# A change to a kernel

A Trainium2 kernel in raw Bass. Each change is traced through the code before it is run; then its result is given, and at the end why.

## The inputs

From the reference program:

~~~python
kernel_name = 'mk_hybrid_d1_jaxref_r8_73b810'
~~~

The reference program's inputs, by name, type and shape:

~~~text
L0_attn_a_x: float32 [8, 512, 128]
L0_attn_a_in_proj_w: float32 [4, 384, 128]
L0_attn_a_in_proj_b: float32 [4, 384]
L0_attn_a_out_proj_w: float32 [4, 128, 128]
L0_attn_a_out_proj_b: float32 [4, 128]
L0_attn_a_ffn1_w: float32 [4, 512, 128]
L0_attn_a_ffn1_b: float32 [4, 512]
L0_attn_a_ffn2_w: float32 [4, 128, 512]
L0_attn_a_ffn2_b: float32 [4, 128]
L0_attn_a_ln1_w: float32 [4, 128]
L0_attn_a_ln1_b: float32 [4, 128]
L0_attn_a_ln2_w: float32 [4, 128]
L0_attn_a_ln2_b: float32 [4, 128]
L0_attn_a_final_w: float32 [128]
L0_attn_a_final_b: float32 [128]
L0_attn_b_W_q: float32 [128, 128]
L0_attn_b_W_k: float32 [128, 128]
L0_attn_b_W_v: float32 [128, 128]
L0_attn_b_W_o: float32 [128, 128]
L0_ffn_centroids: float32 [8, 128]
L0_ffn_Wp: float32 [128, 128]
L0_ffn_bp: float32 [128]
L0_ffn_W1: float32 [8, 128, 512]
L0_ffn_b1: float32 [8, 512]
L0_ffn_W2: float32 [8, 512, 128]
L0_ffn_b2: float32 [8, 128]
~~~

## The kernel

This version passes the check below. Parts that the changes do not touch are left out, as marked.

~~~python
import math
from contextlib import ExitStack
import numpy as np
import concourse.bass as bass
from concourse import mybir
F32 = mybir.dt.float32
BF16 = mybir.dt.bfloat16
ALU = mybir.AluOpType
ACT = mybir.ActivationFunctionType
AX = mybir.AxisListType
P = 128
D = 128
T = 512
TT = T // P
JOBS = 8
H, HD = 16, 8
LAYERS = 4
FT = 4
E = 8
EPS = 1e-5
NEG = -3.0e38
SHIFT = 24.0
N_CONST = 22
ONES_PAIR = float(np.array([0x3F803F80], np.uint32).view(np.float32)[0])
NPART = 3
ROW_ALIBI = NPART * NPART * HD
N_ALIBI = 12
ROW_MAX = 96
ROWS = ROW_MAX + NPART
LOADS = 2 * NPART
PAIRS = H // 2
QUADS = H // 4
CPP = 5
CHUNKS = PAIRS * CPP
CPQ = 2 * CPP
HCOLS = 1536
PCOLS = 1280
SKEW = 2 * CPP
AP_QKV, AP_BV, AP_COL, AP_N = 0, 384, 512, 516
FP_W1, FP_W2, FP_B2, FP_WO, FP_BO, FP_COL, FP_N = 0, 512, 1024, 1152, 1280, 1408, 1414
BP_N = 6 * D
MP_C, MP_WP, MP_BP, MP_B1, MP_N = 0, 8, 136, 137, 137 + 32
STREAMS = (6, 2)
GROUPS = len(STREAMS)
TILE = 256
CAPS = tuple(n * T for n in STREAMS)
GTILES = tuple((2 * n + E * (TILE - 1)) // TILE for n in CAPS)
GROWS = tuple(E * n + (k - 2 * n // TILE) * TILE for n, k in zip(CAPS, GTILES))
GBASE = (0, GROWS[0])
ETILES = sum(GTILES)
WN = 2 * FT * P + FT + D
DEEP = 6
CLEAR = N_ALIBI * H * T // D
CLEARS = -(-sum(GROWS) // CLEAR)
TAIL_LEAD, TAIL_RATE = 4, 1.5
HEAD_LAG, HEAD_RATE = 8, 3.3
def _plain(eng):
    eng.get_value_cache().nocache = True
def hybrid_kernel(nc, x, apack, fpack, final, bpack, mpack, b2e, w1e, w2e,
                  alibi, rope, out, part_scr):
    ctx = ExitStack()
    with ctx:
        def sb(name, shape, dt=F32):
            return ctx.enter_context(nc.sbuf_tensor(name, shape, dt))
        def sem(name):
            return ctx.enter_context(nc.semaphore(name))
        xs = sb("xs", [P, JOBS * TT, D])
        ident = sb("ident", [P, P])
        ident_b = sb("ident_b", [P, P], BF16)
        mask_a = sb("mask_a", [P, P], BF16)
        mask_b = sb("mask_b", [P, P], BF16)
        half = sb("half", [P, TT])
        mhalf = sb("mhalf", [P, TT])
        ones = sb("ones", [P, 1])
        ap_sb = sb("ap_sb", [P, AP_N])
        fp_sb = sb("fp_sb", [P, FP_N])
        fin_sb = sb("fin_sb", [P, 2 * D])
        bp_sb = sb("bp_sb", [P, BP_N])
        mp_sb = sb("mp_sb", [P, MP_B1])
        bqs = sb("bqs", [P, 1])
        mshift = sb("mshift", [P, 1])
        stats = sb("stats", [P, TT, 6])
        mv = sb("mv", [P, TT, 2])
        veps = sb("veps", [P, TT])
        rstd = sb("rstd", [P, TT])
        xn = sb("xn", [P, TT, D])
        xnT = sb("xnT", [P, T])
        xnT2 = sb("xnT2", [P, T])
        qk = sb("qk", [P, 2, T])
        resid = sb("resid", [P, 2, T])
        rtmp = sb("rtmp", [P, 2, T])
        parts = sb("parts", [P, 2, NPART, T], BF16)
        QS = [sb(f"QS{i}", [P, H, T], BF16) for i in range(2)]
        KS = [sb(f"KS{i}", [P, H, T], BF16) for i in range(2)]
        V = [sb(f"V{i}", [P, TT, H, HD + 1]) for i in range(4)]
        big = sb("big", [P, 12288])
        Pq = [big[:, n * 4 * HCOLS:(n + 1) * 4 * HCOLS].rearrange("p (h c) -> p h c", h=4) for n in range(2)]
        WX = WN + 2 * D
        pack = [big[:, WX * n:WX * n + WN] for n in range(DEEP)]
        W1 = [pack[n][:, 0:FT * P] for n in range(DEEP)]
        W2 = [pack[n][:, FT * P:2 * FT * P].rearrange("p (f d) -> p f d", f=FT) for n in range(DEEP)]
        B1 = [pack[n][:, 2 * FT * P:2 * FT * P + FT] for n in range(DEEP)]
        B2 = [pack[n][:, WN - D:WN] for n in range(DEEP)]
        xrows = [big[:, WX * n + WN:WX * (n + 1)].rearrange("p (h d) -> p h d", h=2) for n in range(DEEP)]
        rest = big[:, WX * DEEP:]
        yrows = [rest[:, 2 * D * n:2 * D * (n + 1)].rearrange("p (h d) -> p h d", h=2) for n in range(3)]
        xcols = [rest[:, 768 + TILE * n:768 + TILE * (n + 1)] for n in range(2)]
        hT = [rest[:, 1280 + FT * TILE * n:1280 + FT * TILE * (n + 1)].rearrange("p (f t) -> p f t", f=FT) for n in range(2)]
        fhT = sb("fhT", [P, FT, T])
        ones_square = fhT[:, 0, 0:P]
        rope_sb = fhT
        mx = sb("mx", [P, H, 10])
        mneg = sb("mneg", [P, TT, H])
        mres = sb("mres", [P, TT, H])
        mparts = sb("mparts", [P, TT, P], BF16)
        mT = sb("mT", [NPART * H, T], BF16)
        spare = sb("spare", [P, 4])
        OT = sb("OT", [P, QUADS, T])
        rl = sb("rl", [P, H])
        attn = sb("attn", [P, TT, D])
        attnT = sb("attnT", [P, T])
        xload = rtmp[:, 0, :].rearrange("p (t d) -> p t d", t=TT)
        xpT, sqT = xnT2[:], (rtmp[:, 1, :], ap_sb[:, 0:T])
        cproj = sb("cproj", [P, E])
        cn = sb("cn", [P, 3, E])
        R = sb("R", [P, TT, E + 1])
        s4 = sb("s4", [P, 12, TT])
        s8 = sb("s8", [P, 10, TT, E])
        xnR = sb("xnR", [P, 2, TT, D])
        rstats = sb("rstats", [P, TT, 6])
        rmv = sb("rmv", [P, TT, 2])
        rveps = sb("rveps", [P, TT])
        rrstd = sb("rrstd", [P, TT])
        ones_b = sb("ones_b", [P, P], BF16)
        lower_b = sb("lower_b", [P, P], BF16)
        iota_e = sb("iota_e", [P, TT, E])
        row0 = sb("row0", [P, GROUPS, TT, E])
        iota_m = sb("iota_m", [P, E, CAPS[0] // TILE])
        iota_t = sb("iota_t", [P, GTILES[0]])
        before = sb("before", [P, E + 1, E])
        sel_b = sb("sel_b", [P, TT, E], BF16)
        selsum = sb("selsum", [P, E])
        selsum_b = sb("selsum_b", [P, 2, E], BF16)
        wts = sb("wts", [P, JOBS, 2, TT])
        slotf = sb("slotf", [P, 2, TT])
        chosen = sb("chosen", [P, 4, TT, E])
        picks = sb("picks", [P, 4, TT])
        slots = sb("slots", [P, JOBS, 2 * TT], mybir.dt.uint32)
        tab = sb("tab", [P, 4, GTILES[0]])
        table = [sb(f"table{n}", [P, 2, GTILES[n]], mybir.dt.int32) for n in range(GROUPS)]
        yg = [fp_sb[:, 0:2 * T].rearrange("p (k d) -> p k d", k=2 * TT), xnR[:].rearrange("p n t d -> p (n t) d")]
        x_rows = nc.dram_tensor("x_rows", [sum(GROWS), D], F32, kind="Internal").ap()
        e_pack = nc.dram_tensor("e_pack", [E, P, WN], F32, kind="Internal").ap()
        y_rows = nc.dram_tensor("y_rows", [sum(GROWS), D], F32, kind="Internal").ap()
        bank = [ctx.enter_context(nc.psum_tensor(f"bank{i}", [P, T], F32)) for i in range(8)]
        bankA, bankB = bank[0:3], bank[3:5]
        bankPV, bankF, bankR = bank[5], bank[6], bank[7]
        mT_ps = bankF[:, 0:T // 2].bitcast(BF16)
        bankY = bank[3]
        bankX, bankH = [bank[0], bank[4]], [bank[1:3], [bankPV, bankR]]
        bankT = [bankF, bankR]
        bankG = [bankF, bankR, bankF, bankR]
        const_done = sem("const_done")
        const_zero = sem("const_zero")
        pv_clear = sem("pv_clear")
        load_const = sem("load_const")
        alibi_loaded = [sem(f"alibi_loaded{n}") for n in range(2)]
        alibi_cleared = sem("alibi_cleared")
        x_loaded = [sem(f"x_loaded{n}") for n in range(2)]
        xr_loaded = sem("xr_loaded")
        rope_loaded = sem("rope_loaded")
        fln_step = sem("fln_step")
        frstd_ready = sem("frstd_ready")
        fxn_ready = sem("fxn_ready")
        fxt_ready = sem("fxt_ready")
        fxnT_ready = sem("fxnT_ready")
        apack_loaded = sem("apack_loaded")
        fpack_loaded = sem("fpack_loaded")
        bqs_ready = sem("bqs_ready")
        ln_step = sem("ln_step")
        rstd_ready = sem("rstd_ready")
        xn_ready = sem("xn_ready")
        xt_ready = sem("xt_ready")
        xnT_ready = sem("xnT_ready")
        fin_step = sem("fin_step")
        proj_ready = sem("proj_ready")
        qk_ready = sem("qk_ready")
        rproj_ready = sem("rproj_ready")
        rproj_used = sem("rproj_used")
        v_ready = sem("v_ready")
        p1_ready = sem("p1_ready")
        p2_ready = sem("p2_ready")
        r1_ready = sem("r1_ready")
        p3_ready = sem("p3_ready")
        parts_stored = sem("parts_stored")
        stack_loaded = [sem(f"stack_loaded{g}") for g in range(QUADS)]
        a_ready = sem("a_ready")
        a_used = sem("a_used")
        max_step = sem("max_step")
        mparts_ready = sem("mparts_ready")
        mT_made = sem("mT_made")
        mT_ready = sem("mT_ready")
        m_loaded = sem("m_loaded")
        b_ready = sem("b_ready")
        exp_done = sem("exp_done")
        future_cleared = sem("future_cleared")
        pv_done = sem("pv_done")
        ot_done = sem("ot_done")
        otT_ready = sem("otT_ready")
        norm_step = sem("norm_step")
        norm_done = sem("norm_done")
        attnT_made = sem("attnT_made")
        attnT_ready = sem("attnT_ready")
        o_ready = sem("o_ready")
        x_added = sem("x_added")
        h_ready = sem("h_ready")
        gelu_done = sem("gelu_done")
        y_ready = sem("y_ready")
        f_added = sem("f_added")
        table_ready = sem("table_ready")
        e_packed = sem("e_packed")
        w_loaded = [sem(f"w_loaded{n}") for n in range(DEEP)]
        ex_ready = sem("ex_ready")
        exT_ready = sem("exT_ready")
        eh_ready = sem("eh_ready")
        egelu_done = sem("egelu_done")
        ey_ready = sem("ey_ready")
        ey_added = sem("ey_added")
        y_stored = [sem(f"y_stored{n}") for n in range(3)]
        y_gathered = [sem(f"y_gathered{n}") for n in range(2)]
        combine_step = sem("combine_step")
        combined = sem("combined")
        rln_step = sem("rln_step")
        rrstd_ready = sem("rrstd_ready")
        rfin_step = sem("rfin_step")
        rxn_ready = sem("rxn_ready")
        rxt_made = sem("rxt_made")
        rxnT_ready = sem("rxnT_ready")
        sel_ready = sem("sel_ready")
        rank_made = sem("rank_made")
        slot_step = sem("slot_step")
        slots_ready = sem("slots_ready")
        x_scattered = [sem(f"x_scattered{n}") for n in range(2)]
        x_cleared = sem("x_cleared")
        table_step = sem("table_step")
        c_made = sem("c_made")
        c_step = sem("c_step")
        cproj_step = sem("cproj_step")
        cproj_pow = sem("cproj_pow")
        cproj_ready = sem("cproj_ready")
        xp_ready = sem("xp_ready")
        xpT_ready = sem("xpT_ready")
        r_ready = sem("r_ready")
        pick_step = sem("pick_step")
        sum_step = sem("sum_step")
        weight_step = sem("weight_step")
# ... lines 257 to 261 left out
            def __init__(self, eng, s, n, each, k=0):
                self.eng, self.s, self.base, self.each, self.k = eng, s, n * each, each, k
            def link(self, ins, wait=True):
                ins.then_inc(self.s, 1)
                self.k += 1
                assert self.k <= self.each
                if wait:
                    self.eng.wait_ge(self.s, self.base + self.k)
            def end(self):
                assert self.k == self.each, (self.k, self.each)
        def tiles(buf, J):
            if isinstance(J, int):
                return buf[:, J * TT:(J + 1) * TT, :]
            return buf[:, bass.ds(J * TT, TT), :]
        def tile1(buf, J, t):
            if isinstance(J, int):
                return buf[:, J * TT + t, :]
            return buf[:, bass.ds(J * TT + t, 1), :].rearrange("p a d -> p (a d)")
        A_CHUNKS = [[(0, 0, 3)], [(0, 0, 2), (0, 384, 0)], [(1, 0, 3)], [(1, 0, 2), (1, 384, 0)],
                    [(0, 0, 1), (1, 256, 1)]]
        B_CHUNKS = [[(0, 0, 0)], [(0, 0, 1), (0, 384, 3)], [(1, 0, 0)], [(1, 0, 1), (1, 384, 3)],
                    [(0, 0, 2), (1, 256, 2)]]
        KT_COL = [0, 512, 1024, 896]
        def position(b, i, pos, jobs, job_a, job_b, extras):
            ja, ca = divmod((i + 1) * CHUNKS + pos + SKEW, CHUNKS)
            for what, rel, at in extras:
                if at == (pos, 0) and 0 <= i + rel < jobs:
                    what(b, i + rel)
            if 0 <= ja < jobs and job_a:
                job_a(b, ja, ca)
            if 0 <= i < jobs and job_b:
                job_b(b, i, pos)
            for what, rel, at in extras:
                if at == (pos, 1) and 0 <= i + rel < jobs:
                    what(b, i + rel)
        def order(encoder, rope, tile, finish):
            for n in range(-2 * CHUNKS, ENC * CHUNKS):
                encoder(n // CHUNKS, n % CHUNKS)
            tiles_order(0, lambda n: encoder(ENC + n // CHUNKS, n % CHUNKS), tile, finish,
                        lambda n: rope(-2 + n // CHUNKS, n % CHUNKS))
            for n in range(JOBS * CHUNKS):
                rope(n // CHUNKS, n % CHUNKS)
            tiles_order(1, lambda n: rope(JOBS + n // CHUNKS, n % CHUNKS), tile, finish, None)
        def tiles_order(round_, tail, tile, finish, head):
            p = 0
            for h in range(2 * GTILES[0]):
                while p < min(2 * CHUNKS, TAIL_LEAD + TAIL_RATE * h):
                    tail(p)
                    p += 1
                tile(round_, h // 2, h % 2)
            n = 0
            for q in range(2 * GTILES[1]):
                while head and n < HEAD_RATE * (q - HEAD_LAG):
                    head(n)
                    n += 1
# ... lines 317 to 323 left out
        ROPE_EACH = 4
        ENC = LAYERS * JOBS
        CLEARED = ENC - JOBS + 2
        def ln_init(j):
            return [0, 2, 4, 5, 7, 8, 10, 11][j]
        def ln_index(b, j):
            if isinstance(b, int):
                if b == ENC:
                    return LN_B + j
                if j < 4:
                    return [1, 3, 6, 9][j]
            return b + j + JOBS
        LN_B = JOBS + ENC
        XT_B = ENC
        def slot_loads(round_, k):
            return round_ * len(range(k, ETILES, DEEP))
        def first_of_group(S):
            return S % JOBS in (0, STREAMS[0])
        def last_of_group(S):
            return S % JOBS in (STREAMS[0] - 1, JOBS - 1)
        def group(S):
            return GROUPS * (S // JOBS) + (S % JOBS >= STREAMS[0])
        ROUTE = ENC - JOBS
        COMBINE_FROM, COMBINE_EVERY, COMBINE_BESIDE = (7, 4), (6, 5), (1, STREAMS[0])
        COMBINE = {1: (-2, 27), 2: (-1, 8), 3: (-1, 28), 4: (0, 28), 5: (1, 28), 6: (2, 28), 7: (3, 28)}
        GATHER = {1: (-2, 15), 2: (-2, 36), 3: (-1, 16), 4: (0, 20), 5: (1, 20), 6: (2, 20), 7: (3, 20)}
        def gather_buffer(S):
            return 0 if 4 <= S < JOBS else S % 2
        def gathers(S):
            return sum(gather_buffer(n) == gather_buffer(S) for n in range(S + 1))
        def beside(i):
            return i >= GTILES[0]
# ... lines 356 to 358 left out
            def transposes(rows_ready, n, made):
                pe.wait_ge(rows_ready, n + 1)
                for t in range(TT):
                    last = nc.tensor.transpose(bankF[:, t * P:(t + 1) * P], xn[:, t, :], ident[:])
                last.then_inc(made, 1)
            def route_transposes(S):
                pe.wait_ge(rxn_ready, S + 1)
                if S < JOBS:
                    i = ROUTE + S + 2
                    pe.wait_ge(v_ready, min(i + 3, ENC))
                    pe.wait_ge(mT_ready, min(i + 1, ENC))
                    pe.wait_ge(gelu_done, FT * (i - 1))
                for t in range(TT):
                    last = nc.tensor.transpose(bankT[S // JOBS][:, t * P:(t + 1) * P], xnR[:, S % 2, t, :], ident[:])
                last.then_inc(rxt_made, 1)
            def route_project(S):
                pe.wait_ge(rxnT_ready, S + 1)
                mm(bankT[S // JOBS][:], mp_sb[:, MP_WP:MP_WP + D], xnT2[:], start=True, stop=True).then_inc(xp_ready, 1)
            def route_dots(S):
                pe.wait_ge(cproj_ready, 1)
                pe.wait_ge(xpT_ready, 2 * (S + 1))
                bk, sq = bankT[S // JOBS], sqT[S // JOBS]
                for t in range(TT):
                    mm(bk[:, t * 16:t * 16 + E], xpT[:, t * P:(t + 1) * P], cproj[:], start=True, stop=True)
                    last = mm(bk[:, t * 16 + E:t * 16 + E + 1], sq[:, t * P:(t + 1) * P], ones[:, 0:1],
                              start=True, stop=True)
                last.then_inc(r_ready, 1)
# ... lines 386 to 406 left out
                def xt(b, j):
                    if j == 0 and rope_job:
                        pe.wait_ge(slots_ready, JOBS)
                    if j >= 2:
                        pe.wait_ge(mT_ready, b + j - 1)
                    elif j == 1:
                        pe.wait_ge(v_ready, b + 1)
                    transposes(xn_ready, ln_index(b, j), xt_ready)
                def project(b, j, k):
                    if k == 0:
                        pe.wait_ge(xnT_ready, b + j + 1)
                        if j % 4 == 0:
                            pe.wait_ge(apack_loaded, 4 * (b + j) + 16)
                    else:
                        pe.wait_ge(qk_ready, 2 * (b + j) + 1)
                    mm(bankF[:], ap_sb[:, k * D:(k + 1) * D], xnT[:], start=True, stop=True).then_inc(proj_ready, 1)
                def project_rope(b, j, k):
                    if k == 0:
                        pe.wait_ge(xnT_ready, XT_B + j + 1)
                    else:
                        pe.wait_ge(rproj_used, ROPE_EACH * j + k)
                    mm(bankF[:], bp_sb[:, k * D:(k + 1) * D], xnT[:], start=True, stop=True).then_inc(rproj_ready, 1)
                def project_v(b, j):
                    if rope_job:
                        pe.wait_ge(rproj_used, ROPE_EACH * (j + 1))
                        wv = bp_sb[:, 4 * D:5 * D]
                    else:
                        pe.wait_ge(qk_ready, 2 * (b + j) + 2)
                        wv = ap_sb[:, 2 * D:3 * D]
                    for t in range(TT):
                        last = mm(bankF[:, t * D:(t + 1) * D], xnT[:, t * P:(t + 1) * P], wv, start=True, stop=True)
                    last.then_inc(proj_ready, 1)
# ... lines 439 to 506 left out
                def attn_transposes(b, j):
                    pe.wait_ge(norm_done, TT * (b + j + 1))
                    for t in range(TT):
                        last = nc.tensor.transpose(bankR[:, t * P:(t + 1) * P], attn[:, t, :], ident[:])
                    last.then_inc(attnT_made, 1)
                def out_project(b, j):
                    pe.wait_ge(attnT_ready, b + j + 1)
                    if not rope_job and j % 4 == 0:
                        pe.wait_ge(fpack_loaded, 4 * (b + j) + 16)
                    wo = bp_sb[:, 5 * D:6 * D] if rope_job else fp_sb[:, FP_WO:FP_WO + D]
                    for t in range(TT):
                        last = mm(bankR[:, t * D:(t + 1) * D], attnT[:, t * P:(t + 1) * P], wo, start=True, stop=True)
                    last.then_inc(o_ready, 1)
                def max_transposes(b, j):
                    pe.wait_ge(mparts_ready, b + j + 1)
                    if j >= 2 and not rope_job:
                        pe.wait_ge(gelu_done, FT * (b + j - 1))
                    else:
                        pe.wait_ge(v_ready, b + min(j + 1, jobs - 1) + 1)
                    for t in range(TT):
                        last = nc.tensor.transpose(mT_ps[:, t * P:(t + 1) * P],
                                                   mparts[:, t, :], ident_b[:])
                    last.then_inc(mT_made, 1)
                def ffn_xt(b, j):
                    if j > ROUTE:
                        pe.wait_ge(route_step, 18 * (j - ROUTE - 1) + 1)
                    transposes(fxn_ready, b + j, fxt_ready)
                def ffn_up(b, j, ft):
                    if ft == 0:
                        pe.wait_ge(fxnT_ready, b + j + 1)
                    if ft >= 2:
                        pe.wait_ge(gelu_done, FT * (b + j) + ft - 1)
                    mm(bankG[ft][:], fp_sb[:, FP_W1 + ft * P:FP_W1 + (ft + 1) * P], xnT[:],
                       start=True, stop=True).then_inc(h_ready, 1)
# ... lines 541 to 584 left out
            def rows_to_columns(round_, i):
                n = round_ * ETILES + i
                pe.wait_ge(w_loaded[i % DEEP], 2 * 16 * (slot_loads(round_, i % DEEP) + i // DEEP + 1))
                if i == 0:
                    jobs = ENC + round_ * JOBS
                    pe.wait_ge(a_used, CHUNKS * jobs)
                    pe.wait_ge(exp_done, CHUNKS * jobs)
                if n >= 1:
                    pe.wait_ge(exT_ready, n)
                for h in range(2):
                    last = nc.tensor.transpose(bankX[beside(i)][:, h * P:(h + 1) * P], xrows[i % DEEP][:, h, :], ident[:])
                last.then_inc(ex_ready, 1)
# ... lines 597 to 610 left out
            def down(round_, i):
                n = round_ * ETILES + i
                pe.wait_ge(egelu_done, FT * (n + 1))
                if n >= 1:
                    pe.wait_ge(ey_added, n)
                for h in range(2):
                    for ft in range(FT):
                        last = mm(bankY[:, h * D:(h + 1) * D], hT[n % 2][:, ft, h * P:(h + 1) * P],
                                  W2[i % DEEP][:, ft, :], start=(ft == 0), stop=(ft == FT - 1))
                last.then_inc(ey_ready, 1)
            def tile(round_, i, half_tile):
                if half_tile == 0:
                    if i == 0:
                        rows_to_columns(round_, 0)
                    up(round_, i)
                    if i + 1 < ETILES:
                        rows_to_columns(round_, i + 1)
                else:
                    if i >= 1:
                        down(round_, i - 1)
                    if i == ETILES - 1:
                        down(round_, i)
# ... lines 633 to 639 left out
        def _(act):
            A = nc.scalar.activation
            def route_columns(S):
                act.wait_ge(rxt_made, S + 1)
                A(xnT2[:], bankT[S // JOBS][:], ACT.Copy).then_inc(rxnT_ready, 1)
            def route_squares(S):
                act.wait_ge(xp_ready, S + 1)
                bk = bankT[S // JOBS]
                A(xpT, bk[:], ACT.Identity, bias=mp_sb[:, MP_BP:MP_BP + 1]).then_inc(xpT_ready, 1)
                A(sqT[S // JOBS], bk[:], ACT.Square, bias=mp_sb[:, MP_BP:MP_BP + 1]).then_inc(xpT_ready, 1)
            def attention(base, jobs, rope_job):
                def xnt(b, j):
                    act.wait_ge(xt_ready, (XT_B + j if rope_job else b + j) + 1)
                    if not rope_job and j % 4 == 0:
                        act.wait_ge(apack_loaded, 4 * (b + j) + 16)
                    if rope_job:
                        A(xnT[:], bankF[:], ACT.Copy).then_inc(xnT_ready, 1)
                    else:
                        A(xnT[:], bankF[:], ACT.Identity, bias=ap_sb[:, AP_COL + 1:AP_COL + 2],
                          scale=ap_sb[:, AP_COL:AP_COL + 1]).then_inc(xnT_ready, 1)
                def evac_qk(b, j, k):
                    if k == 0 and j % 4 == 0:
                        A(bqs[:], ap_sb[:, AP_COL + 2:AP_COL + 3], ACT.Copy, scale=1.0 / math.sqrt(HD)).then_inc(bqs_ready, 4)
                        act.wait_ge(bqs_ready, b + j + 4)
                    act.wait_ge(proj_ready, 3 * (b + j) + k + 1)
                    if k == 0 and j >= 1:
                        act.wait_ge(p3_ready, 2 * (b + j))
                    if k == 0:
                        A(qk[:, 0, :], bankF[:], ACT.Identity, bias=bqs[:], scale=1.0 / math.sqrt(HD)).then_inc(qk_ready, 1)
                    else:
                        A(qk[:, 1, :], bankF[:], ACT.Identity,
                          bias=ap_sb[:, AP_COL + 3:AP_COL + 4]).then_inc(qk_ready, 1)
# ... lines 672 to 692 left out
                def evac_ot(b, j, g):
                    act.wait_ge(pv_done, QUADS * (b + j) + g + 1)
                    if g == 0 and j > 0:
                        act.wait_ge(otT_ready, TT * (b + j))
                    A(OT[:, g, :], bankPV[:], ACT.Copy).then_inc(ot_done, 1)
                def evac_attn(b, j):
                    act.wait_ge(attnT_made, b + j + 1)
                    A(attnT[:], bankR[:], ACT.Copy).then_inc(attnT_ready, 1)
# ... lines 701 to 707 left out
                def ffn_x(b, j):
                    act.wait_ge(fxt_ready, b + j + 1)
                    A(xnT[:], bankF[:], ACT.Identity, bias=fp_sb[:, FP_COL + 1:FP_COL + 2],
                      scale=fp_sb[:, FP_COL:FP_COL + 1]).then_inc(fxnT_ready, 1)
                def ffn_gelu(b, j):
                    if j >= 1:
                        act.wait_ge(y_ready, b + j)
                    for ft in range(FT):
                        act.wait_ge(h_ready, FT * (b + j) + ft + 1)
                        A(fhT[:, ft, :], bankG[ft][:], ACT.Gelu,
                          bias=fp_sb[:, FP_COL + 2 + ft:FP_COL + 3 + ft]).then_inc(gelu_done, 1)
# ... lines 719 to 730 left out
            def columns(round_, i):
                n = round_ * ETILES + i
                if i == 0:
                    act.wait_ge(pv_done, QUADS * (ENC + round_ * JOBS))
                act.wait_ge(ex_ready, n + 1)
                A(xcols[n % 2], bankX[beside(i)][:, 0:TILE], ACT.Copy).then_inc(exT_ready, 1)
# ... lines 737 to 753 left out
        def _(dve):
            v = nc.vector
            def ln_stats(n, J, steps=ln_step):
                ch = Chain(dve, steps, n, 3)
                for t in range(TT):
                    last = v.bn_stats(stats[:, t, :], tile1(xs, J, t))
                ch.link(last)
                v.tensor_copy(spare[:, 0:1], half[:, 0:1])
                for t in range(TT):
                    last = v.bn_aggr(mv[:, t, :], stats[:, t, :])
                ch.link(last)
                ch.link(v.tensor_scalar(veps[:], mv[:, :, 1], EPS, None, ALU.add), wait=False)
                ch.end()
            def ln_apply(n, J, power=rstd_ready, done=xn_ready, in_place=False):
                dve.wait_ge(power, n + 1)
                for t in range(TT):
                    row = tile1(xs, J, t)
                    last = v.tensor_scalar(row if in_place else xn[:, t, :], row, mv[:, t, 0:1], rstd[:, t:t + 1],
                                           ALU.subtract, ALU.mult)
                last.then_inc(done, 1)
            def route_stats(n, M):
                ch = Chain(dve, rln_step, n, 3)
                for t in range(TT):
                    last = v.bn_stats(rstats[:, t, :], xs[:, M * TT + t, :])
                ch.link(last)
                for t in range(TT):
                    last = v.bn_aggr(rmv[:, t, :], rstats[:, t, :])
                ch.link(last)
                ch.link(v.tensor_scalar(rveps[:], rmv[:, :, 1], EPS, None, ALU.add), wait=False)
                ch.end()
            def final_apply(M):
                dve.wait_ge(rrstd_ready, 2 * M + 1)
                for t in range(TT):
                    row = xs[:, M * TT + t, :]
                    last = v.tensor_scalar(row, row, rmv[:, t, 0:1], rrstd[:, t:t + 1], ALU.subtract, ALU.mult)
                last.then_inc(rfin_step, 1)
            def expert_apply(S, n):
                M = S % JOBS
                dve.wait_ge(rrstd_ready, n + 1)
                if S >= 2:
                    dve.wait_ge(x_scattered[S % 2], 16 * 2 * TT * (S // 2))
                if S >= JOBS and M < 2:
                    dve.wait_ge(combined, 4)
                for t in range(TT):
                    last = v.tensor_scalar(xnR[:, S % 2, t, :], xs[:, M * TT + t, :], rmv[:, t, 0:1], rrstd[:, t:t + 1],
                                           ALU.subtract, ALU.mult)
                last.then_inc(rxn_ready, 1)
            n2, nrm, sc, xn2, omx, mn, t1_, t2_, ra, rb, i1, i2 = (s4[:, i, :] for i in range(12))
            dot, t1, a, ap1, ss, am1, oh1, oh2, den, pick = (s8[:, i, :, :] for i in range(10))
            def b8(x):
                return x.unsqueeze(2).broadcast_to([P, TT, E])
            def row8(x):
                return x.unsqueeze(1).broadcast_to([P, TT, E])
            def distances(S):
                ch = Chain(dve, route_step, S, 18)
                dve.wait_ge(r_ready, S + 1)
                bk = bankT[S // JOBS]
                ch.link(v.tensor_copy(R[:], bk[:, 0:64].rearrange("p (t c) -> p t c", t=TT)[:, :, 0:E + 1]))
                ch.link(v.tensor_copy(n2, R[:, :, E]), wait=False)
# ... lines 813 to 838 left out
            def first_least(ch, x, least, index, one_hot):
                ch.link(v.tensor_reduce(least, x, axis=AX.X, op=ALU.min))
                ch.link(v.tensor_tensor(pick, x, b8(least), ALU.is_equal))
                ch.link(v.tensor_tensor(pick, pick, iota_e[:], ALU.mult))
                ch.link(v.tensor_reduce(index, pick, axis=AX.X, op=ALU.min))
                ch.link(v.tensor_tensor(one_hot, iota_e[:], b8(index), ALU.is_equal))
            def nearest(S):
                ch = Chain(dve, pick_step, S, 15)
                first_least(ch, a, mn, i1, oh1)
                ch.link(v.scalar_tensor_tensor(out=ap1, in0=oh1, scalar=3.0e38, in1=a, op0=ALU.mult, op1=ALU.add))
            def nearest_2(S):
# ... lines 850 to 857 left out
                else:
                    v.tensor_reduce(t1[:, 0, :], sums, axis=AX.X, op=ALU.add).then_inc(sum_step, 1)
                    dve.wait_ge(sum_step, S - S // JOBS * GROUPS - (S % JOBS > STREAMS[0]))
                    ch.link(v.tensor_tensor(selsum[:], selsum[:], t1[:, 0, :], ALU.add))
                v.tensor_copy(selsum_b[:, S % 2, :], selsum[:]).then_inc(sel_ready, 1)
            def picked(S):
                ch = Chain(dve, pick_step, S, 15, 13)
                both = s8[:, 6:8, :, :]
                v.tensor_tensor(chosen[:, 0:2, :, :], both, a.unsqueeze(1).broadcast_to([P, 2, TT, E]), ALU.mult)
                ch.link(v.tensor_tensor(chosen[:, 2:4, :, :], both, ss.unsqueeze(1).broadcast_to([P, 2, TT, E]), ALU.mult))
                ch.link(v.tensor_reduce(picks[:], chosen[:], axis=AX.X, op=ALU.add), wait=False)
                ch.end()
            def weights(S):
                ch = Chain(dve, weight_step, S, 5)
                dve.wait_ge(route_pow, 2 * S + 2)
                ch.link(v.tensor_tensor(picks[:, 0:2, :], picks[:, 0:2, :], picks[:, 2:4, :], ALU.add))
                ch.link(v.reciprocal(ra, picks[:, 1, :]))
                ch.link(v.tensor_tensor(ra, picks[:, 0, :], ra, ALU.mult))
                ch.link(v.tensor_scalar(rb, ra, 1.0, None, ALU.add))
                w1, w2 = wts[:, S % JOBS, 0, :], wts[:, S % JOBS, 1, :]
                ch.link(v.reciprocal(w1, rb))
                v.tensor_tensor(w2, ra, w1, ALU.mult)
                ch.end()
# ... lines 881 to 922 left out
            def route_layernorm(S):
                M = S % JOBS
                if S < JOBS:
                    dve.wait_ge(f_added, 2 * (ROUTE + M + 1))
                    route_stats(2 * M, M)
                else:
                    dve.wait_ge(x_added, 2 * (ENC + M + 1))
                    route_stats(2 * JOBS + M, M)
            def second_layernorm(M):
                dve.wait_ge(rfin_step, 4 * (M + 1))
                route_stats(2 * M + 1, M)
            def route_apply(S):
                expert_apply(S, 2 * S + 1 if S < JOBS else JOBS + S)
            def combine(S):
                M = S % JOBS
# ... lines 938 to 948 left out
            def rope_ln():
                dve.wait_ge(combined, 1)
                ln_stats(ln_index(ENC, 0), 0)
                dve.wait_ge(xt_ready, XT_B)
                dve.wait_ge(fxt_ready, ENC)
                ln_apply(ln_index(ENC, 0), 0)
            def first_layernorms():
                dve.wait_ge(x_loaded[0], 16)
                ln_stats(ln_init(0), 0)
                ln_apply(ln_init(0), 0, in_place=True)
                dve.wait_ge(xn_ready, ln_init(0) + 1)
                ln_stats(ln_index(0, 0), 0)
                ln_apply(ln_index(0, 0), 0)
            def attention(base, jobs, rope_job):
                def stream(b, j):
                    if isinstance(b, int):
                        return j % JOBS
                    return (b + j) & (JOBS - 1)
                def lns(b, j):
                    if rope_job:
                        dve.wait_ge(combined, j + 1)
                    ln_stats(ln_index(b, j), stream(b, j))
                def lna(b, j):
                    if j >= 1:
                        dve.wait_ge(xt_ready, (XT_B if rope_job else b) + j)
                    if j >= 4 and not rope_job:
                        dve.wait_ge(fxt_ready, b + j - 3)
                    ln_apply(ln_index(b, j), stream(b, j))
                def first_ln(b, j, n):
                    k = 2 * j + n
                    if isinstance(b, int) and 0 < k < JOBS:
                        dve.wait_ge(x_loaded[1], 16)
                        ln_stats(ln_init(k), k)
                        ln_apply(ln_init(k), k, in_place=True)
                        dve.wait_ge(xn_ready, ln_init(k) + 1)
                def split1(b, j, k):
                    dve.wait_ge(qk_ready, 2 * (b + j) + k + 1)
                    if j >= 1:
                        dve.wait_ge(parts_stored, 32 * (b + j))
                    v.tensor_copy(parts[:, k, 0, :], qk[:, k, :]).then_inc(p1_ready, 1)
                def split2(b, j, k):
                    dve.wait_ge(r1_ready, 2 * (b + j) + k + 1)
                    v.tensor_copy(parts[:, k, 1, :], resid[:, k, :]).then_inc(p2_ready, 1)
# ... lines 992 to 1006 left out
                def take_v(b, j):
                    dve.wait_ge(proj_ready, (3 * ENC + j + 1) if rope_job else 3 * (b + j) + 3)
                    dst = V[j % 4][:, :, :, 0:HD]
                    src = bankF[:].rearrange("p (t h d) -> p t h d", t=TT, h=H)
                    if j >= 4:
                        dve.wait_ge(pv_done, QUADS * (b + j - 3))
                    if rope_job:
                        v.tensor_copy(dst, src).then_inc(v_ready, 1)
                    else:
                        bias = ap_sb[:, AP_BV:AP_BV + D].rearrange("p (h d) -> p h d", h=H)
                        v.tensor_tensor(dst, src, bias.unsqueeze(1).broadcast_to([P, TT, H, HD]),
                                        ALU.add).then_inc(v_ready, 1)
                def maxima(b, j, c):
                    pair, k = divmod(c, CPP)
                    dve.wait_ge(a_ready, CHUNKS * (b + j) + c + 1)
                    bk = bankA[c % 3]
                    if k < 4:
                        h = 2 * pair + k // 2
                        dst = mx[:, h, 4 * (k % 2):4 * (k % 2) + 4]
                        src = bk[:].rearrange("p (n c) -> p n c", n=4)
                    else:
                        dst = mx[:, 2 * pair:2 * pair + 2, 8:10]
                        src = bk[:].rearrange("p (h n c) -> p h n c", h=2, n=2)
                    v.tensor_reduce(dst, src, axis=AX.X, op=ALU.max).then_inc(a_used, 1)
# ... lines 1031 to 1044 left out
                def evac_max(b, j):
                    dve.wait_ge(mT_made, b + j + 1)
                    if j >= 1:
                        dve.wait_ge(m_loaded, 48 * (b + j))
                    v.tensor_copy(mT[:], mT_ps[0:NPART * H, :]).then_inc(mT_ready, 1)
                def normalise(b, j, t):
                    dve.wait_ge(otT_ready, TT * (b + j) + t + 1)
                    heads = bankR[:].rearrange("p (h c) -> p h c", h=H)
                    ch = Chain(dve, norm_step, TT * (b + j) + t, 1)
                    ch.link(v.reciprocal(rl[:], heads[:, :, HD]))
                    ch.end()
                    if t == 0 and j > 0:
                        dve.wait_ge(attnT_made, b + j)
                    v.tensor_tensor(attn[:, t, :].rearrange("p (h d) -> p h d", h=H), heads[:, :, 0:HD],
                                    rl[:].unsqueeze(2).broadcast_to([P, H, HD]), ALU.mult).then_inc(norm_done, 1)
                def add_x(b, j):
                    dve.wait_ge(o_ready, b + j + 1)
                    rows = tiles(xs, stream(b, j))
                    o = bankR[:].rearrange("p (t d) -> p t d", t=TT)
                    v.tensor_tensor(rows, rows, o, ALU.add).then_inc(x_added, 1)
                    dve.wait_ge(x_added, 2 * (b + j) + 1)
                    if rope_job:
                        v.tensor_copy(spare[:, 0:1], half[:, 0:1]).then_inc(x_added, 1)
                    else:
                        bo = fp_sb[:, FP_BO:FP_BO + D].unsqueeze(1).broadcast_to([P, TT, D])
                        v.tensor_tensor(rows, rows, bo, ALU.add).then_inc(x_added, 1)
                def ffn_lns(b, j):
                    dve.wait_ge(x_added, 2 * (b + j + 1))
                    ln_stats(b + j, stream(b, j), fln_step)
                def ffn_lna(b, j):
                    ln_apply(b + j, stream(b, j), frstd_ready, fxn_ready)
                def ffn_add(b, j):
                    dve.wait_ge(y_ready, b + j + 1)
                    rows = tiles(xs, stream(b, j))
                    y = bankR[:].rearrange("p (t d) -> p t d", t=TT)
                    v.tensor_tensor(rows, rows, y, ALU.add).then_inc(f_added, 1)
                    dve.wait_ge(f_added, 2 * (b + j) + 1)
                    b2 = fp_sb[:, FP_B2:FP_B2 + D].unsqueeze(1).broadcast_to([P, TT, D])
                    v.tensor_tensor(rows, rows, b2, ALU.add).then_inc(f_added, 1)
# ... lines 1084 to 1112 left out
            def add_bias(round_, i):
                n = round_ * ETILES + i
                dve.wait_ge(ey_ready, n + 1)
                if n >= 3:
                    dve.wait_ge(y_stored[n % 3], 16 * (n // 3))
                v.tensor_tensor(yrows[n % 3], bankY[:, 0:2 * D].rearrange("p (h d) -> p h d", h=2),
                                B2[i % DEEP].unsqueeze(1).broadcast_to([P, 2, D]), ALU.add).then_inc(ey_added, 1)
            def tile(round_, i, half_tile):
                if half_tile and i >= 1:
                    add_bias(round_, i - 1)
                if half_tile and i == ETILES - 1:
                    add_bias(round_, i)
            def finish(round_, q):
                S, at = divmod(q - COMBINE_FROM[round_], COMBINE_EVERY[round_])
                if at == 0 and 0 <= S < COMBINE_BESIDE[round_]:
                    combine(round_ * JOBS + S)
                    if round_ == 0:
                        rope_ln()
                if round_ == 1 and q == 2 * GTILES[1]:
                    for S in range(JOBS + COMBINE_BESIDE[1], 2 * JOBS):
                        combine(S)
# ... lines 1134 to 1139 left out
            def step(ins):
                n[0] += 1
                ins.then_inc(cproj_step, 1)
                dve.wait_ge(cproj_step, n[0])
# ... lines 1144 to 1164 left out
            def rsqrt(n, steps=ln_step, done=rstd_ready):
                pool.wait_ge(steps, 3 * n + 3)
                g.tensor_tensor(rstd[:], veps[:], mhalf[:], ALU.pow).then_inc(done, 1)
# ... lines 1168 to 1203 left out
            def init_stack(i):
                q4, k4 = (S[i][:].rearrange("p h t -> p (h t)").bitcast(F32) for S in (QS, KS))
                g.memset(q4[64:ROW_MAX, :], 0.0).then_inc(const_zero, 1)
                g.memset(k4[64:ROW_MAX, :], 0.0).then_inc(const_zero, 1)
                pool.wait_ge(const_zero, 8 + 3 * i)
                g.memset(k4[ROW_MAX:ROWS, :], ONES_PAIR).then_inc(const_zero, 1)
                pool.wait_ge(const_zero, 9 + 3 * i)
                for S, rows in ((QS, alibi[0]), (KS, alibi[1])):
                    g.dma_start(S[i][ROW_ALIBI:ROW_ALIBI + N_ALIBI, :, :], rows).then_inc(alibi_loaded[i], 16)
            def first_ln(b, j, n):
                k = 2 * j + n
                if isinstance(b, int) and 0 < k < JOBS:
                    rsqrt(ln_init(k))
            def final_rows(M):
                rows = xs[:, M * TT:(M + 1) * TT, :]
                fw = fin_sb[:, 0:D].unsqueeze(1).broadcast_to([P, TT, D])
                fb = fin_sb[:, D:2 * D].unsqueeze(1).broadcast_to([P, TT, D])
                pool.wait_ge(rfin_step, 4 * M + 1)
                g.tensor_tensor(rows, rows, fw, ALU.mult).then_inc(rfin_step, 1)
                pool.wait_ge(rfin_step, 4 * M + 2)
                g.tensor_tensor(rows, rows, fb, ALU.add).then_inc(rfin_step, 1)
                pool.wait_ge(rfin_step, 4 * M + 3)
                pool.wait_ge(xr_loaded, 16 * (M + 1))
                g.tensor_tensor(rows, rows, xload, ALU.add).then_inc(rfin_step, 1)
            def route_rsqrt(n):
                pool.wait_ge(rln_step, 3 * n + 3)
                g.tensor_tensor(rrstd[:], rveps[:], mhalf[:], ALU.pow).then_inc(rrstd_ready, 1)
            def norm_root(S):
                pool.wait_ge(route_step, 18 * S + 2)
                g.tensor_tensor(s4[:, 1, :], s4[:, 0, :], half[:], ALU.pow).then_inc(route_pow, 1)
            def picked_root(S):
                pool.wait_ge(pick_step, 15 * S + 15)
                g.tensor_tensor(picks[:, 2:4, :], picks[:, 2:4, :],
                                half[:].unsqueeze(1).broadcast_to([P, 2, TT]), ALU.pow).then_inc(route_pow, 1)
            def scatter(S, k):
                if S == 0 and k == 0:
                    pool.wait_ge(x_cleared, 16 * 2 * CLEARS)
                if k == 0:
                    pool.wait_ge(slots_ready, S + 1)
                for c in range(2 * k, 2 * k + 2):
                    g.indirect_dma_start(
                        out=x_rows, out_offset=bass.IndirectOffsetOnAxis(ap=slots[:, S % JOBS, c:c + 1], axis=0),
                        in_=xnR[:, S % 2, c % TT, :], in_offset=None).then_inc(x_scattered[S % 2], 16)
# ... lines 1247 to 1265 left out
                def split(b, j, k):
                    n = 2 * (b + j) + k
                    pool.wait_ge(p1_ready, n + 1)
                    g.tensor_tensor(resid[:, k, :], qk[:, k, :], parts[:, k, 0, :], ALU.subtract).then_inc(r1_ready, 1)
                def split3(b, j, k):
                    n = 2 * (b + j) + k
                    pool.wait_ge(p2_ready, n + 1)
                    g.tensor_tensor(parts[:, k, 2, :], resid[:, k, :], parts[:, k, 1, :],
                                    ALU.subtract).then_inc(p3_ready, 1)
                def clear_future(b, j, pair):
                    pool.wait_ge(exp_done, CHUNKS * (b + j) + CPP * (pair + 1))
                    h0 = 2 * (pair % 2)
                    rows = Pq[(pair // 2) % 2][:, h0:h0 + 2, :]
                    for n, blocks in ((6, rows.rearrange("p h (n c) -> p (h n) c", c=T)[:, :, 0:P]),
                                      (2, rows[:, :, KT_COL[3]:KT_COL[3] + P])):
                        g.affine_select(out=blocks, in_=blocks, compare_op=ALU.is_ge, fill=0.0, base=0,
                                        pattern=[[0, n], [1, P]],
                                        channel_multiplier=-1).then_inc(future_cleared, 1)
# ... lines 1284 to 1290 left out
                def second_stack(b, j):
                    if isinstance(b, int) and b + j == 0:
                        pool.wait_ge(p3_ready, 2)
                        init_stack(1)
# ... lines 1295 to 1311 left out
            def tile(round_, i, half_tile):
                pass
# ... lines 1314 to 1337 left out
        def _(sp):
# ... lines 1339 to 1346 left out
            def attention(base, jobs, rope_job):
                def layer(b, j):
                    return (b + j) // JOBS if isinstance(b, int) else ((b + j) >> 3) & (LAYERS - 1)
                def load_front(b, j):
                    if j % 4 == 0:
                        sp.wait_ge(v_ready, b + j)
                        src = apack[bass.ds(layer(b, j), 1)].rearrange("a p n -> p (a n)")
                        sp.dma_start(ap_sb[:], src).then_inc(apack_loaded, 16)
                def load_rear(b, j):
                    if j % 4 == 0 and j > 0:
                        sp.wait_ge(f_added, 2 * (b + j))
                        src = fpack[bass.ds(layer(b, j), 1)].rearrange("a p n -> p (a n)")
                        sp.dma_start(fp_sb[:], src).then_inc(fpack_loaded, 16)
                def store(b, j):
                    for k in range(2):
                        sp.wait_ge(p3_ready, 2 * (b + j) + k + 1)
                        sp.dma_start(part_scr[j % 2, k].rearrange("a p t -> p a t"),
                                     parts[:, k, :, :]).then_inc(parts_stored, 16)
# ... lines 1365 to 1381 left out
                def load_max(b, j):
                    sp.wait_ge(mT_ready, b + j + 1)
                    for a in range(NPART):
                        sp.dma_start(QS[j % 2][ROW_MAX + a:ROW_MAX + a + 1, :, :],
                                     mT[a * H:(a + 1) * H, :]).then_inc(m_loaded, 16)
# ... lines 1387 to 1389 left out
                def pack_experts(b, j):
                    if j == 1:
                        rows = e_pack.rearrange("e p f -> p e f")
                        for dst, src in ((rows[:, :, 0:FT * P], w1e.rearrange("p (e f) -> p e f", e=E)),
                                         (rows[:, :, FT * P:2 * FT * P], w2e.rearrange("p (e f) -> p e f", e=E)),
                                         (rows[:, :, 2 * FT * P:2 * FT * P + FT],
                                          mpack[:, MP_B1:MP_N].rearrange("p (e f) -> p e f", e=E)),
                                         (rows[:, :, WN - D:WN], b2e.unsqueeze(0).broadcast_to([P, E, D]))):
                            sp.dma_start(dst, src).then_inc(e_packed, 16)
                def residual(b, j):
                    if j >= ROUTE:
                        M = j - ROUTE
                        if M >= 1:
                            sp.wait_ge(rfin_step, 4 * M)
                        sp.dma_start(rtmp[:, 0, :].rearrange("p (t d) -> p t d", t=TT),
                                     xv[:, M * TT:(M + 1) * TT, :]).then_inc(xr_loaded, 16)
                def clear_rows(b, j):
                    for n in range(max(2 * (j - 1), 0), min(2 * j, CLEARS)):
                        r0 = n * CLEAR
                        w = min(CLEAR, sum(GROWS) - r0)
                        for rows in (x_rows, y_rows):
                            sp.dma_start(rows[r0:r0 + w, :].rearrange("(r k) d -> r (k d)", k=T // D),
                                         alibi[2].rearrange("a h t -> (a h) t")[0:w * D // T, :]).then_inc(x_cleared, 16)
# ... lines 1413 to 1416 left out
            def load_tile(round_, i):
# ... lines 1418 to 1421 left out
                if at == 0:
                    sp.wait_ge(table_ready, GROUPS * round_ + g + 1)
                    for n in range(2):
                        sp.wait_ge(x_scattered[n], 16 * TT * (round_ * JOBS + (STREAMS[0], JOBS)[g]))
                if i >= DEEP:
                    sp.wait_ge(ey_added, round_ * ETILES + i - DEEP + 1)
# ... lines 1428 to 1434 left out
            def store_tile(round_, i):
                n = round_ * ETILES + i
                sp.wait_ge(ey_added, n + 1)
                sp.dma_start(y_rows[bass.ds(row_of[i], TILE), :].rearrange("(h p) d -> p h d", p=P),
                             yrows[n % 3]).then_inc(y_stored[n % 3], 16)
            row_of = {}
            def tile(round_, i, half_tile):
                if half_tile == 0:
                    if i == 0:
                        for n in range(DEEP - 1):
                            load_tile(round_, n)
                    if i + DEEP - 1 < ETILES:
                        load_tile(round_, i + DEEP - 1)
                elif i >= 1:
                    store_tile(round_, i - 1)
                if half_tile and i == ETILES - 1:
                    store_tile(round_, i)
            def finish(round_, q):
                if round_ == 0 and q == 0:
                    sp.wait_ge(y_ready, ENC)
                    sp.dma_start(rope_sb[:], rope).then_inc(rope_loaded, 16)
# ... lines 1456 to 1460 left out
def kernel(**inputs):
# ... lines 1462 to 1467 left out
    def rep(v):
        return np.broadcast_to(v[..., None, :], (*v.shape[:-1], P, v.shape[-1]))
# ... lines 1470 to 1489 left out
    def part(v):
        return (v.view(np.uint32) & np.uint32(0xFFFF0000)).view(f)
# ... lines 1492 to 1508 left out
    C, S = cos[dim // 2], sin[dim // 2] * np.where(dim % 2 == 0, -1, 1)[:, None].astype(f)
# ... lines 1510 to 1515 left out
    args = [nc.dram_tensor(k, v.shape, F32, kind="ExternalInput").ap() for k, v in arrays.items()]
    out = nc.dram_tensor("out_x", [JOBS, T, D], F32, kind="ExternalOutput").ap()
    part_scr = nc.dram_tensor("part_scr", [2, 2, NPART, P, T], BF16, kind="Internal").ap()
# ... lines 1519 to 1522 left out
~~~

## The check

Each version is built for the chip and then run in the instruction-level simulator with its race detector on. The run must end, and the outputs must be finite and agree with the reference within bounds. A version can fail by a data race, a semaphore race, a deadlock, NaN or inf, wrong values, a read of memory that it has not written, or a refusal by the build. The simulator fills memory that was never written with NaN and refuses most reads of bytes that still belong to an earlier tile.

## Change 1, to the kernel above

~~~diff
--- before.py
+++ after.py
@@ -40,7 +40,7 @@
 FP_W1, FP_W2, FP_B2, FP_WO, FP_BO, FP_COL, FP_N = 0, 512, 1024, 1152, 1280, 1408, 1414
 BP_N = 6 * D
 MP_C, MP_WP, MP_BP, MP_B1, MP_N = 0, 8, 136, 137, 137 + 32
-STREAMS = (6, 2)
+STREAMS = (4, 4)
 GROUPS = len(STREAMS)
 TILE = 256
 CAPS = tuple(n * T for n in STREAMS)
@@ -52,8 +52,8 @@
 DEEP = 6
 CLEAR = N_ALIBI * H * T // D
 CLEARS = -(-sum(GROWS) // CLEAR)
-TAIL_LEAD, TAIL_RATE = 4, 1.5
-HEAD_LAG, HEAD_RATE = 8, 3.3
+TAIL_LEAD, TAIL_RATE = 4, 2.0
+HEAD_LAG, HEAD_RATE = 8, 2.1
 def _plain(eng):
     eng.get_value_cache().nocache = True
 def hybrid_kernel(nc, x, apack, fpack, final, bpack, mpack, b2e, w1e, w2e,
~~~

### Trace

1. The diff, hunk by hunk.
   - `STREAMS` goes from (6, 2) to (4, 4). It feeds `CAPS`, `GTILES`, `GROWS`, `GBASE`, `iota_m`, `iota_t`, `tab`, `table`, `group`, `first_of_group`, `last_of_group`, `beside`, `COMBINE_BESIDE` and the `x_scattered` waits.
   - `TAIL_RATE` goes from 1.5 to 2.0 and `HEAD_RATE` from 3.3 to 2.1. They only change how `tiles_order` interleaves attention positions with tiles.

2. Sizes. Old: `CAPS` (3072, 1024), `GTILES` 8184//256 = 31 and 4088//256 = 15, `GROWS` 26368 and 9984. New: `CAPS` (2048, 2048), `GTILES` 6136//256 = 23 twice, `GROWS` 8*2048 + 7*256 = 18176 twice. `ETILES` stays 46, the row sum stays 36352 and `CLEARS` stays 48. `iota_m` shrinks from 12 to 8 columns; an expert can receive at most 2048 rows of a group, which is 8 tiles. `tab` and `iota_t` shrink to 23, which covers both groups. SBUF does not grow.

3. Does the `sum_step` wait in `nearest_2` still count correctly? First streams are now 0 and 4. S=1 waits for 1. S=3 waits for 3. S=5 waits for 5-0-1 = 4, and 1, 2, 3, 5 give 4. S=7 waits for 6. S=9 waits for 9-2 = 7, which is 6+1. S=13 waits for 13-2-1 = 10, which is 6 plus 9, 10, 11, 13. All are exact.

4. Can later increments meet the `x_scattered` wait of group 0? The wait is 16*4*4 = 256 on each parity. Streams 0 and 2 give 2*8*16 = 256; 1 and 3 likewise. Stream 4 cannot scatter before `expert_apply(4)`, which waits `x_scattered[0]` for 16*8*2 = 256. So 256 is reached by the intended DMAs alone. Group 1 waits for 512, four streams per parity; round 1 adds 512 to each value.

5. Tail length. The tail has 80 positions. At h = 38, 4+2*38 = 80, so it is all issued by h=38 of 46 half tiles. The old version finished at h=51 of 62. Group 1 tiles, which use `bankPV` and `bankR` through `beside`, therefore still follow the whole tail. At h=0 and h=1 the tail reaches positions 4 and 6 in both versions.

6. Does SP block on group 1 too early? Tile 23 is loaded at tile 18, h=36, when SP has issued p < 76. Old: tile 31 at h=52, with all 80 issued. Now SP waits on `table_ready` and the scatters of streams 6 and 7 with positions 76 to 79 of its own tail still unissued.

7. Can the others get there without SP? SP has stored tiles up to 16. `add_bias(17)`, `(18)` and `(19)` need the stores of 14, 15 and 16, all issued. `add_bias(20)` at h=43 is the first to need store 17. DVE finishes the tail at h=38, ahead of that. PE has weights up to tile 22 loaded. The load of tile 23 also needs `ey_added` 18, which `add_bias(17)` gives at h=37. So DVE, PE and Pool can complete routing and the table, provided no SP work in positions 36 to 39 of job ENC+1 feeds them.

8. Is there such SP work? With i = ENC+1 only rel <= -2 is live, job 31 or lower. `load_front` and `load_rear` act when j%4 == 0, so not at 31. `residual(31)` must precede `final_rows(7)`, which must itself precede stream 7's LayerNorm, transposes, distances and scatter, a chain that needs many positions before 40. The extras lists are left out, so this is likely but not shown.

9. Head. The group has 46 half tiles; 2.1*(45-8) = 77.7, so n reaches 78 of 80; the remaining lines of `tiles_order` are left out. The old run reached 70 of 80 and also left a remainder. Head `pass_a` starts at n=30 and uses banks 0 to 2; group 1 tiles use banks 3, 4, 5 and 7, so there is no bank overlap.

10. Combines in round 0. Head combines 1, 2, 3 belong to streams 0..3, exactly the new group 0. Streams 4 to 7 gather from (0, 20) on, after every tile. Combine 0 at q=7 needs tile 22's store, which SP issues at q=1.

11. Combines in round 1. S = 0..3 fall at q = 4, 9, 14, 19, below 46. The final loop at q == 46 takes `range(12, 16)`. Together all eight are combined once. The gathers of S = 0..3 read group 0 rows only, while group 1 stores write from `GBASE[1]` = 18176. `gather` itself is left out.

12. `places`, `tile_table` and `row0` initialisation are left out. The printed code derives groups from `STREAMS`, and the constants agree.

13. Weighing: no printed line breaks. The riskiest point is the earlier SP wait at h=36; it closes through `dve.wait_ge(y_stored[n % 3], 16 * (n // 3))`, which first blocks at h=43, after the tail. A deadlock through an unseen SP extra is the remaining risk. The forecast is a pass.

Verdict before the run: it passes the check (chance of passing: 79 in 100).

### Result

The version passed the check. It also gave the right result on a Trainium2 chip.

## Why change 1 passed

A near version deadlocked:

~~~text
DeadlockException: Deadlock detected!
simulate(): machine quiescent with 7 timeline(s) still parked — deadlock:
  Core 0: SP waits for DVE, DVE waits for SP.
  Core 0: SP is stuck at I-38927 (EventSemaphore, just before kernel.py:1430): table_ready (Sem162) is 1 and must be >= 2. DVE I-33767 (TensorScalarPtr, kernel.py:921) would add 1, but comes 968 instructions after I-32137, where DVE is stuck; 1 more instruction would add to it.
  Core 0: DVE is stuck at I-32137 (TensorTensor, kernel.py:1118): y_stored2 (Sem178) is 80 and must be >= 96. SP I-38958 (DMACopy, kernel.py:1438) would add 16, but comes 12 instructions after I-38927, where SP is stuck; 24 more instructions would add to it.
[cut]
~~~

From that version to this one:

~~~diff
--- before.py
+++ after.py
@@ -53,5 +53,5 @@
 CLEAR = N_ALIBI * H * T // D
 CLEARS = -(-sum(GROWS) // CLEAR)
-TAIL_LEAD, TAIL_RATE = 4, 1.5
+TAIL_LEAD, TAIL_RATE = 4, 2.0
 HEAD_LAG, HEAD_RATE = 8, 2.1
 def _plain(eng):
~~~

Program order on two in-order instruction streams decides this case; the rule comes from the code and the message. SP issues `load_tile(0, 23)`, the first tile of group 1, at h = 36, and blocks on `table_ready` reaching 2. The stores of tiles 17 onward stand behind that wait. DVE runs out of `yrows` slots at `add_bias(20)`, h = 43, where `dve.wait_ge(y_stored[n % 3], 16 * (n // 3))` asks `y_stored[2]` for 96, which needs the store of tile 17. Hence DVE must have issued its share of the group 1 table before h = 43.

`while p < min(2 * CHUNKS, TAIL_LEAD + TAIL_RATE * h)` with `TAIL_RATE` 2.0 issues all 80 tail positions by h = 38, five half tiles early.

With 1.5, only 69 positions precede h = 43. The near version's message shows this: `table_ready (Sem162) is 1 and must be >= 2`, `y_stored2 (Sem178) is 80 and must be >= 96` (five stores, tiles 2 to 14), and the DVE instruction that would raise `table_ready` 968 instructions after the stuck one.

The (6, 2) kernel was safe at 1.5: its wait for tile 31 comes at h = 52, after the tail ended at h = 51.

The trace in hindsight. The forecast was right. Steps 6 and 7 decided it: they found SP's early wait at h = 36, the end of the tail at h = 38 and the first blocking `add_bias(20)` at h = 43. The near version stopped at exactly that pair of waits. 

Step 8 rested on left-out extras lists and said so ("likely but not shown"). Step 12 rested on left-out `places` and `tile_table`, and steps 9 and 11 partly on the left-out rest of `tiles_order` and on `gather`. The pass settles these for the simulator: no SP work in positions 76 to 79 closes a cycle. The chip run gave the right result too.

To carry over. When a change to group sizes or issue rates moves a wait in one engine's program order, find the half tile where that wait is issued, and the first later wait by which the producing engine needs work queued behind it. The producer's increment must be issued before that second point.
